# A change to a kernel

A Trainium2 kernel in raw Bass. Each change is traced through the code before it is run; then its result is given, and at the end why.

## The inputs

The reference program's inputs, by name, type and shape:

~~~text
x: float32 [8, 256, 128]
ctx_1024: float32 [8, 64, 128]
L0_attn_W_Q: float32 [16, 64, 128]
L0_attn_W_K: float32 [16, 64, 128]
L0_attn_W_V: float32 [16, 64, 128]
L0_attn_W_O: float32 [16, 128, 64]
L0_xattn_Wq: float32 [128, 128]
L0_xattn_bq: float32 [128]
L0_xattn_Wk: float32 [128, 128]
L0_xattn_bk: float32 [128]
L0_xattn_Wv: float32 [128, 128]
L0_xattn_bv: float32 [128]
L0_xattn_Wo: float32 [128, 128]
L0_xattn_bo: float32 [128]
L0_ffn_router_w: float32 [128, 14]
L0_ffn_rms_w: float32 [14, 128]
L0_ffn_w1: float32 [14, 128, 256]
L0_ffn_w2: float32 [14, 256, 128]
L0_ffn_rms_w_s: float32 [2, 128]
L0_ffn_w1_s: float32 [2, 128, 256]
L0_ffn_w2_s: float32 [2, 256, 128]
L1_attn_W_q: float32 [512, 128]
L1_attn_W_k: float32 [512, 128]
L1_attn_W_v: float32 [128, 128]
L1_attn_W_alpha_w: float32 [512, 128]
L1_attn_W_alpha_b: float32 [512]
L1_attn_W_o: float32 [128, 128]
L1_xattn_Wq: float32 [128, 128]
L1_ffn_router_w: float32 [64, 128]
L1_ffn_e_bias: float32 [64]
L1_ffn_Wg: float32 [64, 128, 64]
L1_ffn_Wu: float32 [64, 128, 64]
L1_ffn_Wd: float32 [64, 64, 128]
L1_ffn_SWg: float32 [128, 128]
L1_ffn_SWu: float32 [128, 128]
L1_ffn_SWd: float32 [128, 128]
~~~

## The kernel

This version passes the check below. Parts that the changes do not touch are left out, as marked.

~~~python
import math
from contextlib import ExitStack
import numpy as np
import concourse.bass as bass
from concourse import mybir
from concourse.alu_op_type import AluOpType as ALU
ACT = mybir.ActivationFunctionType
AX = mybir.AxisListType
F32 = mybir.dt.float32
F32R = mybir.dt.float32r
I32 = mybir.dt.int32
U32 = mybir.dt.uint32
F16 = mybir.dt.float16
ds = bass.ds
B, S, D = 8, 256, 128
N = B * S
T = N // 128
SC = 64
CH = 512
NC_ = N // CH
H0, DH = 16, 64
PAIRS = H0 // 2
# ... lines 23 to 33 left out
def decoder_program(nc, a, out):
# ... lines 35 to 38 left out
    ctx = ExitStack()
# ... lines 40 to 63 stand in the diff
        "coef_out": ("split_out1", B * SPLITS // 4 * 16),
# ... lines 65 to 76 left out
        "diag_done": ("q_done", 4),
# ... lines 78 to 83 stand in the diff
    }
    def sem(name):
        name = COUNTS_ON[name][0] if name in COUNTS_ON else name
        if name not in sems:
            sems[name] = ctx.enter_context(nc.semaphore(name))
        return sems[name]
    def on(name, n):
        return COUNTS_ON[name][1] + n
    def sb(name, shape, dt=F32, scope=ctx):
        return scope.enter_context(nc.sbuf_tensor(name, shape, dt))
    with ctx:
        PS = ctx.enter_context(nc.psum_tensor("PS", [128, 8 * CH], F32))
        def bank(n, w=CH, k=1):
            return PS[:, n * CH:n * CH + (k - 1) * CH + w]
        Xp = sb("Xp", [128, (B + 1) * S])
        X = Xp[:, S:].rearrange("p (t d) -> p t d", d=D)
# ... lines 100 to 155 left out
        R = H1 * S
        r0b = [keep[:, n * R:n * R + R] for n in range(2)]
# ... lines 158 to 169 stand in the diff
        Ul = sb("Ul", [128, CH], F32R, sa)
        mn = sb("mn", [128, 2, 4], F32, sa)
        ls = sb("ls", [128, 2, 4], F32, sa)
# ... lines 173 to 179 stand in the diff
        cv = sb("cv", [128, 4, 128], F32, cx)
# ... lines 181 to 184 left out
        wraw.close()
        WR = [sb(f"WR{k}", [128, 2 * HID], F32, sa) for k in range(2)]
        WS = [sb(f"WS{k}", [128, 4 * HID], F32R, sa) for k in range(2)]
        sa.close()
# ... lines 189 to 341 left out
        def scores(par, q):
            r, h = q // 2, q % 2
# ... lines 344 to 352 stand in the diff
            return slice(start, start + n) if isinstance(start, int) else ds(start, n)
# ... lines 354 to 357 left out
        STEPS = 2 * PAIRS
        def tiles(c):
            return range(4 * c, 4 * c + 4)
        def turn(n, c):
            return NC_ * n + c + (B - NC_ if n > 2 else 0)
        def ln_stats(dve, n, c, src=None):
# ... lines 364 to 369 left out
            if n == 1:
                dve.wait_ge(sem("ln_ag"), turn(n, c) + 1)
                dve.tensor_scalar(msx[:, tiles(c).start:tiles(c).stop], mv[:, tiles(c).start:tiles(c).stop, 1],
                                  1.0 + RMS_EPS, RMS_EPS * LN_EPS, ALU.mult, ALU.add)
            ln_shift(dve, turn(n, c), slice(4 * c, 4 * c + 4))
# ... lines 375 to 378 left out
        def ln_factors(pool, n, c):
            cc, k = slice(2 * c, 2 * c + 2) if n == 2 else slice(4 * c, 4 * c + 4), turn(n, c)
# ... lines 381 to 384 left out
        def ln_norm(act, n, c, src=None):
            act.wait_ge(sem("ln_factor"), 2 * turn(n, c) + 2)
# ... lines 387 to 396 left out
        def ln_hi(act, n, c):
            act.wait_ge(sem("ln_T"), turn(n, c) + 1)
            act.activation(XTh[:, c * CH:c * CH + CH], ln_bank(n, c), ACT.Copy).then_inc(sem("ln_hi"), 1)
        def ln_lo(dve, n, c):
            dve.wait_ge(sem("ln_hi"), turn(n, c) + 1)
            dve.tensor_tensor(XTl[:, c * CH:c * CH + CH], ln_bank(n, c), XTh[:, c * CH:c * CH + CH].bitcast(F32),
                              ALU.subtract).then_inc(sem("ln_lo"), 1)
# ... lines 404 to 411 left out
        def half(x, h):
            return x[:, h * HALF:h * HALF + HALF]
        def later(x, h):
            return half(x, h).rearrange("p (h t) -> p h t", t=S)[:, :, 1:]
# ... lines 416 to 425 left out
        def in_turn(first, second, behind):
            for c in range(NC_ + behind):
                if c < NC_:
                    first(c)
                if c >= behind:
# ... lines 431 to 445 stand in the diff
                              ("ebias", ebias), ("wsh", wsh)):
                sp.dma_start(dst[tuple([slice(None)] * len(dst.shape))], a[name]).then_inc(sem("l1_in"), 16)
            flat = lambda x, e: x[cols(e, 1), :, :].rearrange("o p n -> p (o n)")
# ... lines 449 to 454 left out
            def split_out(i, m):
                q, r = m // 3, m % 3
                if r < 2:
                    sp.dma_start(flat(w3s, i * 8 + 2 * q + r), WS[m % 2][:, 0:768].bitcast(F32)).then_inc(sem(f"split_out{m % 2}"), 16)
# ... lines 459 to 465 stand in the diff
                    raw_in(i, m)
# ... lines 467 to 501 left out
            def gates_in(j, s, half):
                for e in range(2):
                    cc = slice(half * 2 * CH, half * 2 * CH + 2 * CH)
                    sp.dma_start(GW[s][64 * e:64 * e + 64, cc],
                                 coef[cols(j * 2 + e, 1), cc].to_broadcast([64, 2 * CH])).then_inc(sem(f"gates_in{s}{half}"), 16)
# ... lines 507 to 520 left out
            def next_gates(j, s, more):
                for half in range(2):
                    sp.wait_ge(sem("fh_done"), j * 4 + 2 * half - 5)
# ... lines 524 to 537 left out
            for r in range(2):
                sp.wait_ge(sem("last_rows"), on("last_rows", 2 * r + 2))
                tt = slice(T - 4 + 2 * r, T - 2 + 2 * r)
# ... lines 541 to 543 left out
        def _(pool):
# ... lines 545 to 559 left out
            pool.affine_select(out=blockones[:, :], in_=blockones[:, :], compare_op=ALU.is_ge, fill=0.0,
# ... lines 561 to 568 stand in the diff
            pool.tensor_tensor(kn[:, :], kn[:, :], neghalf[:, 0:B], ALU.pow).then_inc(sem("ctx_pool"), 1)
            def divide(g, k):
                slot, par = (k - 1) % 4, (k - 1) % 2
                pool.wait_ge(sem("rl_done"), g + 1)
                for r, w in ((0, 128), (1, 256)):
                    v = P[:, slot, 256 * r:256 * r + 2 * w].rearrange("p (h c) -> p h c", h=2)
                    f = rl[:, par, 2 * r:2 * r + 2].rearrange("p (h o) -> p h o", o=1).to_broadcast([128, 2, w])
# ... lines 576 to 580 left out
            def split_rest(i, m, raw, w):
                pool.wait_ge(sem("w_rounded"), i * SPLITS + m + 1)
                pool.tensor_tensor(WS[m % 2][:, w:2 * w], raw, WS[m % 2][:, 0:w].bitcast(F32), ALU.subtract).then_inc(sem("split_done"), 1)
            def split_step(i, k):
# ... lines 585 to 592 left out
                elif r == 2:
                    pool.wait_ge(sem(f"split_out{m % 2}"), i * SPLITS // 2 * 16 + m // 2 * 16)
                    pool.tensor_tensor(WS[m % 2][:, 0:HID].bitcast(F32), WR[m % 2][:, 0:HID],
                                       rw[:, cols(i * 4 + q, 1)].to_broadcast([128, HID]), ALU.mult).then_inc(sem("w_rounded"), 1)
# ... lines 597 to 600 left out
            with pool.Fori(0, B // 2) as i:
                for k in range(STEPS):
# ... lines 603 to 626 left out
            for c in range(NC_):
                cc = slice(4 * c, 4 * c + 4)
                pool.wait_ge(sem("ln_mv"), turn(1, c) + 1)
# ... lines 630 to 708 left out
            halves = (slice(0, 8), slice(8, 16))
# ... lines 710 to 713 left out
            def shared_rest(c):
                pool.wait_ge(sem("sh_hh"), on("sh_hh", c + 1))
                if c >= 2:
                    pool.wait_ge(sem("sh_down"), on("sh_down", c - 1))
                pool.tensor_tensor(FHL[:, c % 2, :], FH[:, c % 2, :], FHH[:, c % 2, :].bitcast(F32), ALU.subtract).then_inc(sem("sh_hl"), 1)
# ... lines 719 to 726 left out
            for h, tt in enumerate(halves):
                pool.wait_ge(sem("f_step"), F_GROUPS + h)
# ... lines 729 to 735 stand in the diff
                early_product(k)
# ... lines 737 to 740 left out
            for h, tt in enumerate(halves):
                pool.wait_ge(sem("f_hi"), h + 1)
                pool.tensor_tensor(GI1[:, tt, 64:128], FM[:, tt, :], GI1[:, tt, 0:64].bitcast(F32), ALU.subtract).then_inc(sem("gates_split"), 1)
# ... lines 744 to 747 left out
        @block.scalar
# ... lines 749 to 769 stand in the diff
                src = bank(2 + b % 2)[:, b // 2 * 128:b // 2 * 128 + 128]
                act.activation(G2[:, b, :], src, ACT.Copy, scale=kn[:, b:b + 1]).then_inc(sem("ctx_act"), 1)
            def exps(g, k):
                par, slot = (k - 1) % 2, (k - 1) % 4
                for q in range(4):
                    c, w = piece(q)
                    act.wait_ge(sem("masked"), g * 4 + q + 1)
                    last = act.activation(P[:, slot, c:c + w], P[:, slot, c:c + w], ACT.Exp, scale=-1.0,
                                          bias=mn[:, par, q:q + 1], accum_out=ls[:, par, q:q + 1])
                last.then_inc(sem("exp_done"), 1)
            with act.Fori(0, B // 2) as i:
                for k in range(STEPS):
                    g = i * STEPS + k
# ... lines 783 to 791 stand in the diff
            in_turn(lambda c: ln_norm(act, 0, c), lambda c: ln_hi(act, 0, c), 1)
# ... lines 793 to 795 left out
            for c in range(NC_):
                act.wait_ge(sem("q_pe"), NC_ + c + 1)
                act.activation(RQ[:, c * CH:c * CH + CH], bank(c), ACT.Ln, scale=float(DX)).then_inc(sem("q_act"), 1)
            for c in range(NC_):
                act.wait_ge(sem("q_act"), NC_ + c + 1)
                act.activation(RQ[:, c * CH:c * CH + CH], RQ[:, c * CH:c * CH + CH], ACT.Exp, scale=-0.5).then_inc(sem("q_act"), 1)
            act.wait_ge(sem("ctx_pe"), CTX_PE["ke_ready"])
            act.activation(kTe[:, :], bank(0), ACT.Copy).then_inc(sem("ctx_act"), 1)
            act.wait_ge(sem("ctx_pe"), CTX_PE["ve_ready"])
            act.activation(vE[:, :, :], bank(1, CH, 2)[0:64, :].rearrange("p (b d) -> p b d", b=B), ACT.Copy).then_inc(sem("ctx_act"), 1)
            act.wait_ge(sem("ctx_pe"), CTX_PE["kk_ready"])
            act.activation(KK[:, :], bank(3), ACT.Copy, scale=1.0 / math.sqrt(D)).then_inc(sem("ctx_act"), 1)
            def scaled_rows(c):
                act.wait_ge(sem("rms"), 2 * c + 2)
                for t in tiles(c):
                    act.activation(XS[:, t, :], X[:, t, :], ACT.Identity, scale=rsx[:, t:t + 1], bias=nbx[:, t:t + 1]).then_inc(sem("xs_done"), 1)
            def scaled_T(c):
                act.wait_ge(sem("ln_T"), NC_ + c + 1)
                act.activation(XTs[:, c * CH:c * CH + CH], bank(c), ACT.Copy).then_inc(sem("ln_hi"), 1)
# ... lines 815 to 823 left out
            def shared_sum(c):
                act.wait_ge(sem("down_done"), 4 * c + 4 if c >= 2 else 8)
                act.activation(OT[:, c * CH:c * CH + CH], bank(c), ACT.Copy).then_inc(sem("sums_out"), 1)
            for n in range(8):
# ... lines 828 to 831 left out
                if n % 2 == 0:
                    act.wait_ge(sem("ln_factor"), 2 * turn(1, n // 2) + 2)
                if n == 4:
                    act.wait_ge(sem("xs_late"), 8)
                for t in (2 * n, 2 * n + 1):
                    act.activation(X[:, t, :], X[:, t, :], ACT.Identity, scale=rs[:, t:t + 1], bias=nb[:, t:t + 1]).then_inc(sem("ln_x"), 1)
            def slot_silu(j):
                act.wait_ge(sem("hs_ready"), on("hs_ready", j + 1))
                if j >= 2:
                    act.wait_ge(sem("ht_ready"), on("ht_ready", j - 1))
                act.activation(hS[j % 2][:, :], slot_h, ACT.Silu).then_inc(sem("hs_done"), 1)
            def slot_out(j):
                act.wait_ge(sem("yt_ready"), on("yt_ready", j + 1))
                if j >= RING:
                    act.wait_ge(sem(f"ys_out{j % RING}"), on(f"ys_out{j % RING}", j // RING * 16))
                act.activation(Y[j % RING][:, :], slot_y, ACT.Copy).then_inc(sem("yt_done"), 1)
# ... lines 848 to 861 left out
            def pair_norm(b):
                act.wait_ge(sem("ln_factor"), 2 * turn(2, b) + 2)
                for t in pair(b):
                    act.activation(X[:, t, :], part(sum2(b), t) if b else X[:, t, :], ACT.Identity, scale=rs[:, t:t + 1], bias=nb[:, t:t + 1]).then_inc(sem("ln_x"), 1)
            def pair_hi(b):
                act.wait_ge(sem("ln_T"), turn(2, b) + 1)
                act.activation(XTh[:, b * S:b * S + S], XT2, ACT.Copy).then_inc(sem("ln_hi"), 1)
            def query_and_decay(t):
# ... lines 870 to 878 left out
                act.activation(QS[:, p, :], QB, ACT.Copy, scale=1.0 / math.sqrt(64)).then_inc(sem("qs_done"), 1)
# ... lines 880 to 925 left out
            for g in range(B):
# ... lines 927 to 942 left out
                act.activation(half(dfb[g % 2], 1), state_input(1), ACT.Abs, scale=2.0).then_inc(sem("abs_done"), 1)
                if g == 0:
                    decay_in(1, bank(3))
            def rows_T(c):
                act.wait_ge(sem("ln_T"), turn(3, c) + 1)
                act.activation(XTf[:, c * CH:c * CH + CH], ln_bank(3, c), ACT.Copy).then_inc(sem("ln_hi"), 1)
# ... lines 949 to 958 left out
            for c in range(NC_):
                act.wait_ge(sem("e_pe"), c + 1)
                act.activation(PE_T[:, c * CH:c * CH + CH], bank(c)[0:64, :], ACT.Copy).then_inc(sem("e_act"), 1)
            in_turn(lambda c: ln_norm(act, 4, c), lambda c: ln_hi(act, 4, c), 1)
            for c in range(NC_):
                act.wait_ge(sem("router_T"), c + 1)
                act.activation(FL[:, c * CH:c * CH + CH], bank(4 + c)[0:64, :], ACT.Copy).then_inc(sem("router_out"), 1)
                if c % 2:
                    h = c // 2
                    act.wait_ge(sem("logits_T"), NC_ + h + 1)
                    act.activation(SCo[:, 8 * h:8 * h + 8, :], bank(4 + h).rearrange("p (t e) -> p t e", e=E1), ACT.Exp,
                                   scale=-1.0).then_inc(sem("f_exp"), 1)
            def early_out(k):
# ... lines 972 to 978 left out
                act.activation(UE[k], bank(5 if k < 14 else 6), ACT.Copy).then_inc(sem("ft_done"), 1)
            for c in range(NC_):
# ... lines 981 to 987 left out
                if c >= 2:
                    act.wait_ge(sem("sh_down"), on("sh_down", c - 1))
                act.activation(FHH[:, c % 2, :], FH[:, c % 2, :], ACT.Copy).then_inc(sem("sh_hh"), 1)
            for h in range(2):
                act.wait_ge(sem("f_step"), F_STEPS - 1 + h)
                act.activation(GI1[:, 8 * h:8 * h + 8, 0:64], FM[:, 8 * h:8 * h + 8, :], ACT.Copy).then_inc(sem("f_hi"), 1)
            for c in range(NC_):
                act.wait_ge(sem("gates_T"), c + 1)
                act.activation(SELT1[:, c * CH:c * CH + CH], bank(GATE_BANKS[c]), ACT.Copy).then_inc(sem("gates_out"), 1)
            def coef_out(c):
                act.wait_ge(sem("gates_T"), NC_ + c + 1)
                act.activation(FL[:, c * CH:c * CH + CH], bank(4 + c % 2 * 2)[0:64, :], ACT.Copy).then_inc(sem("coef_T"), 1)
            def round_f(U, k):
                act.wait_ge(sem("fh_done"), U + 1)
                act.activation(FHH[:, (k - 1) % 4, :], FH[:, (k - 1) % 4, :], ACT.Copy).then_inc(sem("fhh_done"), 1)
            act.wait_ge(sem("sh_down"), on("sh_down", NC_))
# ... lines 1004 to 1016 left out
            def final_sum(c):
                act.wait_ge(sem("fdown_done"), E1 * 2 + 7 + c)
                act.activation(OT1[:, c * CH:c * CH + CH], bank(c), ACT.Copy).then_inc(sem("sums_out"), 1)
# ... lines 1020 to 1027 left out
        def _(dve):
            dve.wait_ge(sem("consts"), 7)
            dve.memset(sel2[:, 64:72].bitcast(F32), 0.0)
            dve.tensor_tensor(sel2[:, 0:64], ident[:, 0:64], ident[:, 64:128], ALU.add).then_inc(sem("sel2_done"), 1)
            dve.tensor_reduce(halfones[:, :], ident[:, :].rearrange("p (a c) -> p a c", a=2), AX.X, ALU.add).then_inc(sem("halves"), 1)
# ... lines 1033 to 1042 stand in the diff
            dve.tensor_tensor(ck[:, :, :], by_head(0), bias(0, 4), ALU.add).then_inc(sem("ctx_dve"), 1)
            dve.wait_ge(sem("ctx_act"), CTX_ACT["ck_exp"])
            dve.tensor_scalar(ce[:, :, :], ce[:, :, :], 1.0, -1.0, ALU.min, ALU.add).then_inc(sem("ctx_dve"), 1)
            dve.wait_ge(sem("ctx_dve"), CTX_DVE["ck_neg"])
# ... lines 1047 to 1054 stand in the diff
            dve.tensor_tensor(GBT[:, :, :], bank(0, CH, 2).rearrange("p (b d) -> p b d", b=B),
                              blockones[:, :].rearrange("p (o d) -> p o d", o=1).to_broadcast([128, B, 128]),
                              ALU.mult).then_inc(sem("ctx_dve"), 1)
            def split_x(b, slot):
                dve.tensor_tensor(xl[slot][:, :], xall[:, ds(b * S, S)] if not isinstance(b, int) else xall[:, b * S:b * S + S],
                                  xh[slot][:, :].bitcast(F32), ALU.subtract).then_inc(sem("xl_done"), 1)
# ... lines 1061 to 1068 stand in the diff
            dve.wait_ge(sem("consts"), 7)
            dve.tensor_copy(wrh[:, 0:E0R], wr_in[:, :]).then_inc(sem("ctx_dve"), 1)
            dve.wait_ge(sem("ctx_dve"), CTX_DVE["wr_split"] - 1)
            dve.tensor_tensor(wrl[:, 0:E0R], wr_in[:, :], wrh[:, 0:E0R].bitcast(F32), ALU.subtract).then_inc(sem("ctx_dve"), 1)
            dve.wait_ge(sem("ctx_act"), CTX_ACT["g2_done"])
            dve.memset(bank(2, CH, 2), 0.0).then_inc(sem("s_ready"), 1)
            dve.wait_ge(sem("x_in"), 16)
            def mask_and_max(g, k):
                par, slot = (k - 1) % 2, (k - 1) % 4
                dve.wait_ge(sem("s_ready"), g + 1)
                dve.memset(scratch[:, 5:6], 0.0)
                for q in range(4):
                    c, w = piece(q)
                    dve.tensor_tensor_reduce(out=P[:, slot, c:c + w], in0=scores(par, q), in1=cmask[:, 256 - w:256],
                                             scale=1.0, scalar=3e38, op0=ALU.add, op1=ALU.min,
                                             accum_out=mn[:, par, q:q + 1]).then_inc(sem("masked"), 1)
            def invert(g, k):
                par = (k - 1) % 2
                dve.wait_ge(sem("exp_done"), g + 1)
                dve.reciprocal(rl[:, par, :], ls[:, par, :]).then_inc(sem("rl_done"), 1)
# ... lines 1089 to 1096 stand in the diff
                for k in range(STEPS):
                    g = i * STEPS + k
# ... lines 1099 to 1120 stand in the diff
                ln_lo(dve, 0, c)
            for c in range(NC_):
                cc = slice(c * CH, c * CH + CH)
# ... lines 1124 to 1139 left out
            dve.tensor_tensor(abr[32:33, :], abias[:, :], abr[0:1, :].bitcast(F32), ALU.subtract).then_inc(sem("l1_split"), 1)
            dve.tensor_tensor(wr1l[:, 0:E1], wr1_in[:, :], wr1h[:, 0:E1].bitcast(F32), ALU.subtract).then_inc(sem("l1_split"), 1)
            dve.tensor_tensor(wdl[:, :], wd_in[:, :], wdh[:, :].bitcast(F32), ALU.subtract).then_inc(sem("l1_split"), 1)
            dve.tensor_scalar(wo1e[:, :], wo1[:, :], EPS / 2, None, ALU.mult)
            dve.tensor_tensor(wshl[:, :], wsh[:, :], wshh[:, :].bitcast(F32), ALU.subtract).then_inc(sem("l1_split"), 1)
            for c in range(NC_):
                cc = slice(c * CH, c * CH + CH)
# ... lines 1147 to 1176 left out
            def choose(c):
# ... lines 1178 to 1191 left out
                dve.tensor_scalar(by_tile(chosen[:, :, cc]), RP[:, cc, 0:E0R], 2.9e38, None, ALU.is_ge).then_inc(sem("chosen_done"), 1)
# ... lines 1193 to 1309 left out
                    dve.wait_ge(sem("ht_ready"), on("ht_ready", i - 1))
                    if i >= 4:
                        dve.wait_ge(sem("yt_ready"), on("yt_ready", i - 3))
# ... lines 1313 to 1515 left out
            def last_norm():
                dve.wait_ge(sem("ln_factor"), 2 * turn(3, 3) + 2)
# ... lines 1518 to 1555 left out
            def shared_hidden(c):
                dve.wait_ge(sem("sh_u"), on("sh_u", c + 1))
# ... lines 1558 to 1600 left out
            def rest_f(U, k):
                dve.wait_ge(sem("fhh_done"), U + 1)
                dve.tensor_tensor(FHL[:, (k - 1) % 4, :], FH[:, (k - 1) % 4, :], FHH[:, (k - 1) % 4, :].bitcast(F32),
                                  ALU.subtract).then_inc(sem("fhl_done"), 1)
            dve.wait_ge(sem("sh_hl"), on("sh_hl", NC_))
            dve.wait_ge(sem("sh_hh"), on("sh_hh", NC_))
# ... lines 1607 to 1613 stand in the diff
            with dve.Fori(2, E1 // 4) as i:
# ... lines 1615 to 1628 left out
            dve.wait_ge(sem("ln_factor"), 2 * turn(5, NC_ - 1) + 2)
# ... lines 1630 to 1632 left out
        def _(pe):
            def mm3(dst, l, r, start=True, stop=True, skip=False):
                pe.matmul(dst, l[0], r[0], start=start, stop=False, skip_group_check=skip)
# ... lines 1636 to 1649 stand in the diff
                fold(n)
            pe.wait_ge(sem("ctx_in"), 64)
            pe.wait_ge(sem("consts"), 7)
            for n in range(2):
                for p in range(4):
# ... lines 1655 to 1662 stand in the diff
                last = pe.matmul(bank(2)[:, 2 * p:2 * p + 2], csq[:, p, :], halfones[:, :], start=True, stop=True)
# ... lines 1664 to 1666 left out
            for b in range(B):
                r = slice(b % 2 * 64, b % 2 * 64 + 64)
# ... lines 1669 to 1677 left out
            def project_u(g, k):
                b, p = k // PAIRS, k % PAIRS
                for h in range(2):
                    w = slice((2 * p + h) * 128, (2 * p + h) * 128 + 128)
                    last = mm3(UB[:, h * S:h * S + S], (Mh[:, w], Ml[:, w]), (xh[b][:, :], xl[b][:, :]))
                last.then_inc(sem("u_ready"), 1)
            def transposes(g, k):
                slot = (k - 2) % 4
                pe.wait_ge(sem("norm_done"), g + 1)
                pe.wait_ge(sem("pt_done"), g + 1)
                for h in range(2):
# ... lines 1689 to 1708 stand in the diff
                    g = i * STEPS + k
                    b = k // PAIRS
# ... lines 1711 to 1734 stand in the diff
                mm3(bank(4 + c), (wqh[:, :], wql[:, :]), (XTh[:, cc], XTl[:, cc])).then_inc(sem("q_pe"), 1)
# ... lines 1736 to 1748 left out
            for c in range(NC_):
                pe.wait_ge(sem("q_done"), c + 1)
                for t in tiles(c):
                    dst = bank(4 + c)[:, t % 4 * 128:t % 4 * 128 + 128]
                    last = pe.matmul(dst, Q[:, t * 128:t * 128 + 128], G2[:, t // 2, :], start=True, stop=True)
# ... lines 1754 to 1778 left out
            def shared_up(n):
# ... lines 1780 to 1782 left out
                else:
                    pe.wait_ge(sem("chosen_done"), on("chosen_done", n + 1))
                if n == 8:
                    pe.wait_ge(sem("xt_done"), on("xt_done", NT))
                    pe.wait_ge(sem("hs_done"), on("hs_done", NT))
                pe.matmul(bank(4 + m), WS0[:, e, m * 128:m * 128 + 128], XTs[:, c * CH:c * CH + CH],
                          start=True, stop=True).then_inc(sem("up_ready"), 1)
            def shared_out(n):
                c, e, m = n // 4, n // 2 % 2, n % 2
                pe.wait_ge(sem("sg_done"), n + 1)
                pe.matmul(bank(c), WS0[:, e, HID + m * 128:HID + m * 128 + 128], Hf[:, n % 4, :],
                          start=n % 4 == 0, stop=n % 4 == 3, skip_group_check=True).then_inc(sem("down_done"), 1)
# ... lines 1795 to 1799 left out
            def ranks():
                pe.wait_ge(sem("chosen_done"), on("chosen_done", NC_))
# ... lines 1802 to 1835 left out
                    pe.wait_ge(sem("hs_done"), on("hs_done", j))
                pe.matmul(slot_h, xTs[j % 2][:, :], W1E[:, ds(e, HID)], start=True, stop=True).then_inc(sem("hs_ready"), 1)
            def hidden_T(j):
                pe.wait_ge(sem("hs_done"), on("hs_done", j + 1))
# ... lines 1840 to 1842 left out
                pe.transpose(slot_hT[:, 128:256], hS[j % 2][:, 128:256], ident[:, :]).then_inc(sem("ht_ready"), 1)
# ... lines 1844 to 1849 left out
                last.then_inc(sem("yt_ready"), 1)
# ... lines 1851 to 2095 left out
                    start=False, skip=True).then_inc(sem("sh_down"), 1)
# ... lines 2097 to 2110 left out
            for c in range(NC_):
# ... lines 2112 to 2114 left out
                mm3(bank(6), (wshh[:, 0:128], wshl[:, 0:128]), (XTh[:, cc], XTl[:, cc])).then_inc(sem("sh_g"), 1)
                if c:
                    pe.wait_ge(sem("sh_h"), on("sh_h", c))
                mm3(bank(7), (wshh[:, 128:256], wshl[:, 128:256]), (XTh[:, cc], XTl[:, cc])).then_inc(sem("sh_u"), 1)
# ... lines 2119 to 2141 left out
            def gate_weights(k):
# ... lines 2143 to 2147 left out
                pe.matmul(bank(GATE_BANKS[k % 2]), fsel[s][:, :, :].rearrange("p e i -> p (e i)"), SELT1[:, c * CH:c * CH + CH],
                          start=True, stop=True).then_inc(sem("fgb_ready"), 1)
# ... lines 2150 to 2164 left out
            def expert_unit(i, k):
# ... lines 2166 to 2169 left out
                mm3(bank(4 + k % 2), *gate_product(k)).then_inc(sem("g_ready"), 1)
                pe.wait_ge(sem("fh_done"), U)
                mm3(bank(6 + k % 2), *up_product(k)).then_inc(sem("fu_ready"), 1)
# ... lines 2173 to 2192 left out
def host_layout(v):
    f = np.ascontiguousarray
    x, c = v["x"].reshape(N, D), v["ctx_1024"].reshape(B * SC, D)
    tiles = lambda m: m.reshape(-1, 128, m.shape[-1]).transpose(1, 0, 2)
    lay = lambda *m: np.stack(m, axis=1)
    rows = lambda m: m.reshape(2, 2, 4, DH, D).transpose(1, 3, 0, 2, 4).reshape(128, PAIRS, D)
    both = lambda n: np.concatenate([v["L0_ffn_" + n + "_s"], v["L0_ffn_" + n]])
# ... lines 2200 to 2206 stand in the diff
        "wr0": v["L0_ffn_router_w"], "rw": both("rms_w").T,
        "w12": np.concatenate([both("w1"), both("w2").reshape(E0, 2, 128, D).transpose(0, 2, 1, 3).reshape(E0, 128, HID)], axis=2),
# ... lines 2209 to 2213 left out
        "w3": np.concatenate([v["L1_ffn_" + n].reshape(E1 // 2, 2, D, I1).transpose(0, 2, 1, 3).reshape(E1 // 2, D, 128)
                              for n in ("Wg", "Wu")] + [v["L1_ffn_Wd"].reshape(E1 // 2, 128, D)], axis=2),
    }.items()}
def kernel(**inputs):
# ... lines 2218 to 2223 left out
    out = nc.dram_tensor("out", (128, T, D), F32, kind="ExternalOutput").ap()
    decoder_program(nc, drams, out)
    got = run_bass_kernel_spmd(nc, [{"in_" + k: m for k, m in arrays.items()}], core_ids=[0])
    return got.results[0]["out"].transpose(1, 0, 2).reshape(B, S, D)
~~~

## The check

Each version is built for the chip and then run in the instruction-level simulator with its race detector on. The run must end, and the outputs must be finite and agree with the reference within bounds. A version can fail by a data race, a semaphore race, a deadlock, NaN or inf, wrong values, a read of memory that it has not written, or a refusal by the build. The simulator fills memory that was never written with NaN and refuses most reads of bytes that still belong to an earlier tile.

## Change 1, to the kernel above

~~~diff
--- before.py
+++ after.py
@@ -40,24 +40,24 @@
     sems = {}
     COUNTS_ON = {
         "sh_g": ("u_ready", B * PAIRS),
-        "sh_u": ("vo_ready", B * PAIRS),
+        "sh_u": ("vo_ready", B * PAIRS // 2),
         "sh_sg": ("u_hi", B * PAIRS),
         "sh_h": ("u_lo", B * PAIRS),
         "sh_hh": ("exp_done", B * PAIRS + 1),
         "sh_hl": ("rl_done", B * PAIRS + 1),
-        "sh_down": ("pv_done", B * PAIRS + 3),
+        "sh_down": ("pv_done", B * PAIRS // 2 + 2),
         "xt_ready": ("t_ready", B * PAIRS + 2),
         "hs_ready": ("s_ready", B * PAIRS + 1),
-        "ht_ready": ("fold", 8),
+        "ht_ready": ("fold", 4),
         "xt_done": ("pt_done", B * PAIRS + 3),
         "ht_done": ("masked", 4 * (B * PAIRS + 1)),
-        "hs_done": ("vo_done", B * PAIRS + 1),
+        "hs_done": ("vo_done", B * PAIRS // 2 + 1),
         "yt_done": ("xh_done", B + 1),
         "hot_done": ("xl_done", B + 1),
-        "chosen_done": ("fold_lo", 8),
+        "chosen_done": ("fold_lo", 6),
         "route_consts": ("norm_done", B * PAIRS + 2),
         "route_init": ("split_done", B // 2 * SPLITS + 2),
-        "yt_ready": ("fold_hi", 8),
+        "yt_ready": ("fold_hi", 6),
         "xs_out": ("raw_in0", B * SPLITS // 4 * 16),
         "we_in": ("raw_in1", B * SPLITS // 4 * 16),
         "decay_out": ("split_out0", B * SPLITS // 4 * 16),
@@ -78,6 +78,8 @@
         "rank_ready": ("consts", 8),
         "last_rows": ("lg_exp", 1),
         "ys_out0": ("ctx_in", 64),
+        "fgb_ready": ("z_ready", B * PAIRS // 2 + 3),
+        "f_mask": ("z_out", B * PAIRS // 2 + 3),
         "ys_out1": ("w_vo_in", 32),
         "ys_out2": ("w_qk_in", 32),
         "ys_out3": ("l1_in", 16 * 7),
@@ -158,12 +160,15 @@
         sa = ExitStack()
         Mh = sb("Mh", [128, H0 * 128], F32R, sa)
         Ml = sb("Ml", [128, H0 * 128], F32R, sa)
-        NVh = sb("NVh", [128, H0 * 128], F32R, sa)
-        NVl = sb("NVl", [128, H0 * 128], F32R, sa)
+        wv = sb("wv", [128, H0 * DH], F32, sa)
+        wvh = sb("wvh", [128, H0 * DH], F32R, sa)
+        wvl = sb("wvl", [128, H0 * DH], F32R, sa)
+        wo = sb("wo", [128, PAIRS, 128], F32, sa)
         xall = sb("xall", [128, (B + 1) * S], F32, sa)
         xh = [sb(f"xh{k}", [128, S], F32R, sa) for k in range(2)]
         xl = [sb(f"xl{k}", [128, S], F32R, sa) for k in range(2)]
-        VO = sb("VO", [128, 2, H0, 128], F32, sa)
+        V = sb("V", [128, 2, H0 * DH], F32, sa)
+        ZT = sb("ZT", [128, 2, S], F32, sa)
         P = sb("P", [128, 4, 768], F32, sa)
         PT = sb("PT", [128, 2, 2, 384], F32, sa)
         Uh = sb("Uh", [128, CH], F32R, sa)
@@ -173,7 +178,7 @@
         rl = sb("rl", [128, 2, 4], F32, sa)
         rw = sb("rw", [128, E0], F32, sa)
         wraw = ExitStack()
-        w64 = {n: sb("w64" + n, [128, PAIRS, 128], F32, wraw) for n in "qkvo"}
+        w64 = {n: sb("w64" + n, [128, PAIRS, 128], F32, wraw) for n in "qk"}
         cx = ExitStack()
         ce = sb("ce", [128, 4, 128], F32, cx)
         ck = sb("ck", [128, 4, 128], F32, cx)
@@ -344,9 +349,9 @@
             c = (2 * par + r) * CH + h * (128 if r == 0 else 256)
             return PS[:, c:c + (128 if r == 0 else 256)]
         PTP = bank(4, CH, 2).rearrange("p (a c) -> p a c", a=2)[:, :, 0:384]
-        UB, OB = bank(6), bank(7)
+        UB, OB, ZB = bank(6), bank(7), bank(0)
         def fold_bank(n):
-            return bank(4 + n % 4)
+            return bank(4 + n)
         def bias(n, w):
             return brow[:, n * 128:n * 128 + 128].rearrange("p (o d) -> p o d", o=1).to_broadcast([128, w, 128])
         def cols(start, n):
@@ -431,15 +436,15 @@
                     second(c - behind)
         @block.sync
         def _(sp):
-            for n in "vo":
-                sp.dma_start(w64[n][:, :, :], a["w64" + n]).then_inc(sem("w_vo_in"), 16)
+            for n in "qk":
+                sp.dma_start(w64[n][:, :, :], a["w64" + n]).then_inc(sem("w_qk_in"), 16)
             sp.dma_start(ctxT[:, :], a["ctxT"]).then_inc(sem("ctx_in"), 16)
             sp.dma_start(wx[:, :, :], a["wx"]).then_inc(sem("ctx_in"), 16)
             sp.dma_start(brow[:, :], a["brow"]).then_inc(sem("ctx_in"), 16)
             sp.dma_start(bq[:, :], a["bq"]).then_inc(sem("ctx_in"), 16)
-            for n in "qk":
-                sp.dma_start(w64[n][:, :, :], a["w64" + n]).then_inc(sem("w_qk_in"), 16)
             sp.dma_start(xall[:, 0:N], a["xT"]).then_inc(sem("xT_in"), 16)
+            sp.dma_start(wv[:, :], a["wv"]).then_inc(sem("w_vo_in"), 16)
+            sp.dma_start(wo[:, :, :], a["wo"]).then_inc(sem("w_vo_in"), 16)
             sp.dma_start(X, a["x"]).then_inc(sem("x_in"), 16)
             sp.dma_start(wr_in[:, :], a["wr0"]).then_inc(sem("wr_in"), 16)
             for name, dst in (("wd", wd_in), ("abias", abias), ("wo1", wo1), ("wqe", wqe), ("wr1", wr1_in),
@@ -459,7 +464,7 @@
                 else:
                     sp.dma_start(flat(w12f, i * 4 + q), WS[m % 2][:, 0:2 * HID].bitcast(F32)).then_inc(sem(f"split_out{m % 2}"), 16)
             sp.dma_start(rw[:, :], a["rw"]).then_inc(sem("rw_in"), 16)
-            sp.wait_ge(sem("fold"), 8)
+            sp.wait_ge(sem("fold"), 4)
             with sp.Fori(0, B // 2) as i:
                 for m in range(SPLITS):
                     sp.wait_ge(sem("split_done"), i * SPLITS + m + 1)
@@ -561,8 +566,8 @@
                                base=DX - 1, pattern=[[DX, HX], [0, DX]], channel_multiplier=-1).then_inc(sem("consts"), 1)
             pool.memset(xall[:, N:], 0.0).then_inc(sem("consts"), 1)
             pool.memset(P[:, 2, :], 0.0).then_inc(sem("norm_done"), 1)
-            pool.memset(PT[:, 1, :, :], 0.0).then_inc(sem("pt_done"), 1)
-            pool.memset(VO[:, :, :, :], 0.0).then_inc(sem("vo_done"), 1)
+            pool.memset(PT[:, :, :, :], 0.0).then_inc(sem("pt_done"), 1)
+            pool.memset(V[:, :, :], 0.0).then_inc(sem("vo_done"), 1)
             pool.wait_ge(sem("ctx_dve"), CTX_DVE["ck_done"])
             pool.tensor_tensor(csq[:, :, :], ck[:, :, :], ck[:, :, :], ALU.mult).then_inc(sem("ctx_pool"), 1)
             pool.wait_ge(sem("ctx_dve"), CTX_DVE["kn_sum"])
@@ -729,7 +734,7 @@
                 g8 = lambda x: x[:, tt, :].rearrange("p t (g e) -> p (t g) e", e=8)
                 pool.tensor_tensor(g8(FM), g8(SF), gm[:, tt, :].rearrange("p t (g o) -> p (t g) o", o=1)
                                    .to_broadcast([128, 64, 8]), ALU.mult).then_inc(sem("f_mask"), 1)
-                pool.wait_ge(sem("f_mask"), h + 1)
+                pool.wait_ge(sem("f_mask"), on("f_mask", h + 1))
                 pool.tensor_tensor(FM[:, tt, :], FM[:, tt, :], zero[:, 0:1].rearrange("p (t o) -> p t o", o=1)
                                    .to_broadcast([128, 8, E1]), ALU.add).then_inc(sem("f_pool"), 1)
             for k in range(6, 10):
@@ -749,21 +754,23 @@
         def _(act):
             def fold_high(n):
                 act.wait_ge(sem("fold"), n + 1)
-                dst = (NVh if n < 4 else Mh)[:, n % 4 * CH:n % 4 * CH + CH]
-                act.activation(dst, fold_bank(n), ACT.Copy, scale=1.0 if n < 4 else -1.0 / math.sqrt(DH)).then_inc(sem("fold_hi"), 1)
+                act.activation(Mh[:, n * CH:n * CH + CH], fold_bank(n), ACT.Copy, scale=-1.0 / math.sqrt(DH)).then_inc(sem("fold_hi"), 1)
+            def value_high(n):
+                act.wait_ge(sem("w_vo_in"), 32)
+                act.activation(wvh[:, n * CH:n * CH + CH], wv[:, n * CH:n * CH + CH], ACT.Copy).then_inc(sem("fold_hi"), 1)
             for n in range(4):
                 fold_high(n)
             act.wait_ge(sem("ctx_dve"), CTX_DVE["ck_biased"])
             act.activation(ce[:, :, :], ck[:, :, :], ACT.Exp).then_inc(sem("ctx_act"), 1)
             act.activation(wqh[:, :], wx[:, 3, :], ACT.Copy).then_inc(sem("ctx_act"), 1)
-            for n in range(4, 8):
-                fold_high(n)
             def split_x(b, slot):
                 act.activation(xh[slot][:, :], xall[:, ds(b * S, S)] if not isinstance(b, int) else xall[:, b * S:b * S + S],
                                ACT.Copy).then_inc(sem("xh_done"), 1)
             act.wait_ge(sem("xT_in"), 16)
             act.wait_ge(sem("consts"), 8)
             split_x(0, 0)
+            for n in range(2):
+                value_high(n)
             act.wait_ge(sem("ctx_pool"), CTX_POOL["kn_done"])
             act.wait_ge(sem("ctx_pe"), CTX_PE["g2_ready"])
             for b in range(B):
@@ -783,9 +790,10 @@
                     act.wait_ge(sem("u_ready"), g + 1)
                     act.activation(Uh[:, :], UB, ACT.Copy).then_inc(sem("u_hi"), 1)
                     exps(g, k)
-                    act.wait_ge(sem("vo_ready"), g + 1)
-                    t, q4 = k % 2, k % 8 // 2
-                    act.activation(VO[:, t, 4 * q4:4 * q4 + 4, :], UB, ACT.Copy).then_inc(sem("vo_done"), 1)
+                    if k % 2:
+                        t, half_ = k // 2 % 2, k // 4 % 2
+                        act.wait_ge(sem("vo_ready"), i * (STEPS // 2) + k // 2 + 1)
+                        act.activation(V[:, t, half_ * CH:half_ * CH + CH], UB, ACT.Copy).then_inc(sem("vo_done"), 1)
                     if k in (4, 12):
                         split_x(i * 2 + (1 if k == 4 else 2), 1 if k == 4 else 0)
             exps(B * PAIRS, 0)
@@ -1033,10 +1041,13 @@
             by_head = lambda n: bank(n).rearrange("p (a d) -> p a d", a=4)
             def fold_rest(n):
                 dve.wait_ge(sem("fold_hi"), n + 1)
-                cols = slice(n % 4 * CH, n % 4 * CH + CH)
-                hi, lo = (NVh, NVl) if n < 4 else (Mh, Ml)
-                dve.scalar_tensor_tensor(lo[:, cols], fold_bank(n), 1.0 if n < 4 else -1.0 / math.sqrt(DH),
-                                         hi[:, cols].bitcast(F32), ALU.mult, ALU.subtract).then_inc(sem("fold_lo"), 1)
+                cols = slice(n * CH, n * CH + CH)
+                dve.scalar_tensor_tensor(Ml[:, cols], fold_bank(n), -1.0 / math.sqrt(DH),
+                                         Mh[:, cols].bitcast(F32), ALU.mult, ALU.subtract).then_inc(sem("fold_lo"), 1)
+            def value_low(n):
+                cols = slice(n * CH, n * CH + CH)
+                dve.wait_ge(sem("fold_hi"), 4 + n + 1)
+                dve.tensor_tensor(wvl[:, cols], wv[:, cols], wvh[:, cols].bitcast(F32), ALU.subtract).then_inc(sem("fold_lo"), 1)
             for n in range(4):
                 fold_rest(n)
             dve.wait_ge(sem("ctx_pe"), CTX_PE["ck_ready"])
@@ -1047,8 +1058,6 @@
             dve.tensor_tensor(ck[:, :, :], ck[:, :, :], ce[:, :, :], ALU.max).then_inc(sem("ctx_dve"), 1)
             dve.wait_ge(sem("ctx_pe"), CTX_PE["cv_ready"])
             dve.tensor_tensor(cv[:, :, :], by_head(1), bias(1, 4), ALU.add).then_inc(sem("ctx_dve"), 1)
-            for n in range(4, 8):
-                fold_rest(n)
             dve.wait_ge(sem("ctx_pe"), CTX_PE["kn_ready"])
             dve.tensor_scalar(kn[:, :], bank(2, B), float(S), None, ALU.mult).then_inc(sem("ctx_dve"), 1)
             dve.wait_ge(sem("ctx_pe"), CTX_PE["gt_ready"])
@@ -1061,8 +1070,10 @@
             dve.wait_ge(sem("xh_done"), 1)
             split_x(0, 0)
             dve.memset(Xp[:, 0:S], 0.0)
-            dve.wait_ge(sem("fold_lo"), 8)
+            dve.wait_ge(sem("fold_lo"), 4)
             dve.memset(bank(7), 0.0).then_inc(sem("acc_free"), 1)
+            for n in range(2):
+                value_low(n)
             dve.wait_ge(sem("ctx_act"), CTX_ACT["wq_hi"])
             dve.tensor_tensor(wql[:, :], wx[:, 3, :], wqh[:, :].bitcast(F32), ALU.subtract).then_inc(sem("ctx_dve"), 1)
             dve.wait_ge(sem("wr_in"), 16)
@@ -1089,8 +1100,11 @@
             def copy_pt(g, k):
                 dve.wait_ge(sem("t_ready"), g + 1)
                 dve.tensor_copy(PT[:, k % 2, :, :], PTP).then_inc(sem("pt_done"), 1)
-            def add_out(b, g):
-                dve.wait_ge(sem("pv_done"), g + 1)
+            def copy_z(n, units=slice(0, 2)):
+                dve.wait_ge(sem("z_ready"), n)
+                dve.tensor_copy(ZT[:, units, :], ZB.rearrange("p (u s) -> p u s", u=2)[:, units, :]).then_inc(sem("z_out"), 1)
+            def add_out(b, n):
+                dve.wait_ge(sem("pv_done"), n)
                 x = Xp[:, ds(b * S, S)] if not isinstance(b, int) else Xp[:, b * S:b * S + S]
                 dve.tensor_tensor(x, x, OB[:, 0:256], ALU.add).then_inc(sem("acc_free"), 1)
             with dve.Fori(0, B // 2) as i:
@@ -1099,22 +1113,32 @@
                     mask_and_max(g, k)
                     dve.wait_ge(sem("u_hi"), g + 1)
                     dve.tensor_tensor(Ul[:, :], UB, Uh[:, :].bitcast(F32), ALU.subtract).then_inc(sem("u_lo"), 1)
-                    copy_pt(g, k)
-                    if k in (2, 10):
-                        add_out(i * 2 + k // 8, g)
-                    invert(g, k)
+                    if k % 2:
+                        copy_pt(g, k)
+                        if k in (3, 11):
+                            add_out(i * 2 + k // 8, i * (STEPS // 2) + k // 2 + 1)
+                        invert(g, k)
+                    else:
+                        copy_z(i * (STEPS // 2) + k // 2 + 1)
+                        invert(g, k)
+                        copy_pt(g, k)
                     if k in (4, 12):
                         dve.wait_ge(sem("xh_done"), i * 2 + (2 if k == 4 else 3))
                         split_x(i * 2 + (1 if k == 4 else 2), 1 if k == 4 else 0)
             G = B * PAIRS
             mask_and_max(G, 0)
+            copy_z(G // 2 + 1)
             copy_pt(G, 0)
             invert(G, 0)
-            copy_pt(G + 1, 1)
+            copy_z(G // 2 + 2, slice(0, 1))
             for c in range(3):
+                if c == 1:
+                    copy_pt(G + 1, 1)
+                if c == 2:
+                    copy_z(G // 2 + 3, slice(1, 2))
                 dve.wait_ge(sem("acc_free"), 2 * c + 4)
                 ln_stats(dve, 0, c)
-            add_out(B, G + 2)
+            add_out(B, G // 2 + 2)
             dve.wait_ge(sem("acc_free"), B + 2)
             ln_stats(dve, 0, 3)
             for c in range(NC_):
@@ -1607,7 +1631,7 @@
             dve.wait_ge(sem("sh_down"), on("sh_down", NC_))
             for k in range(16):
                 dve.wait_ge(sem("f_early"), k + 1)
-                dve.wait_ge(sem("fgb_ready"), k + 1)
+                dve.wait_ge(sem("fgb_ready"), on("fgb_ready", k + 1))
                 dve.tensor_tensor(FH[:, k % 4, :], SG[k], bank(GATE_BANKS[k % 2]), ALU.mult).then_inc(sem("fh_done"), 1)
                 if k:
                     rest_f(k, k)
@@ -1636,14 +1660,11 @@
                 pe.matmul(dst, l[0], r[1], start=False, stop=False, skip_group_check=skip)
                 return pe.matmul(dst, l[1], r[0], start=False, stop=stop, skip_group_check=skip)
             def fold(n):
-                pe.wait_ge(sem("w_vo_in" if n < 4 else "w_qk_in"), 32)
-                if n >= 4:
-                    pe.wait_ge(sem("fold_lo"), n - 2)
-                l, r = (w64["v"], w64["o"]) if n < 4 else (w64["q"], w64["k"])
+                pe.wait_ge(sem("w_qk_in"), 32)
                 for h in range(4):
                     for m in range(2):
-                        rows, p = slice(m * 64, m * 64 + 64), n % 4 // 2 * 4 + h
-                        last = pe.matmul(fold_bank(n + m)[:, h * 128:h * 128 + 128], l[rows, p, :], r[rows, p, :], start=True, stop=True)
+                        rows, p = slice(m * 64, m * 64 + 64), n // 2 * 4 + h
+                        last = pe.matmul(fold_bank(n + m)[:, h * 128:h * 128 + 128], w64["q"][rows, p, :], w64["k"][rows, p, :], start=True, stop=True)
                         if h == 3:
                             last.then_inc(sem("fold"), 1)
             for n in (0, 2):
@@ -1655,8 +1676,6 @@
                     dst = bank(n)[:, p * 128:p * 128 + 128]
                     last = pe.matmul(dst, ctxT[:, p * 128:p * 128 + 128], wx[:, n, :], start=True, stop=True)
                 last.then_inc(sem("ctx_pe"), 1)
-            for n in (4, 6):
-                fold(n)
             pe.wait_ge(sem("halves"), 1)
             pe.wait_ge(sem("ctx_pool"), CTX_POOL["ck_sq"])
             for p in range(4):
@@ -1689,20 +1708,30 @@
                     for j, c in enumerate((h * 128, 256 + h * 256, 384 + h * 256)):
                         last = pe.transpose(bank(4 + h)[:, j * 128:j * 128 + 128], P[:, slot, c:c + 128], ident[:, :])
                 last.then_inc(sem("t_ready"), 1)
-            def weighted_sums(g, k, turn=None):
-                p, par = (k - 3) % PAIRS, (k - 3) % 2
+            def head_values(g, k, units=(0, 1)):
                 pe.wait_ge(sem("pt_done"), g + 1)
-                if p == 0:
+                for blk in range(2):
+                    for u in units:
+                        p = (k - 4 + u) % PAIRS
+                        for h in range(2):
+                            dst = ZB[h * DH:h * DH + DH, u * S + blk * 128:u * S + S]
+                            col = (2 * p + h) * DH
+                            last = pe.matmul(dst, V[:, blk, col:col + DH], PT[:, u, h, 256 * blk:256 + 128 * blk],
+                                             start=blk == 0 and u == 0, stop=blk == 1, skip_group_check=True)
+                last.then_inc(sem("z_ready"), 1)
+            def heads_out(n, k, turn=None):
+                pe.wait_ge(sem("z_out"), n)
+                first = (k - 5) % PAIRS
+                if first == 0:
                     pe.wait_ge(sem("acc_free"), turn * 2 + k // PAIRS + 2)
-                for h in range(2):
-                    for dst, blk, half in ((0, 0, 0), (128, 1, 0), (128, 2, 1)):
-                        first = p == 0 and h == 0 and dst == 0
-                        last = pe.matmul(OB[:, dst:dst + 128], PT[:, par, h, blk * 128:blk * 128 + 128],
-                                         VO[:, half, 2 * p + h, :], start=first, stop=(p == PAIRS - 1 and h == 1),
-                                         skip_group_check=True)
+                for u in range(2):
+                    for r in range(2):
+                        last = pe.matmul(OB[:, r * 128:r * 128 + 128], ZT[:, u, r * 128:r * 128 + 128], wo[:, first + u, :],
+                                         start=first + u + r == 0, stop=first + u == PAIRS - 1, skip_group_check=True)
                 last.then_inc(sem("pv_done"), 1)
-            pe.wait_ge(sem("fold_lo"), 8)
+            pe.wait_ge(sem("fold_lo"), 6)
             pe.wait_ge(sem("consts"), 7)
+            pe.wait_ge(sem("w_vo_in"), 32)
             pe.wait_ge(sem("acc_free"), 1)
             with pe.Fori(0, B // 2) as i:
                 for k in range(STEPS):
@@ -1711,24 +1740,36 @@
                     if k % PAIRS == 0:
                         pe.wait_ge(sem("xl_done"), i * 2 + b + 1)
                         pe.wait_ge(sem("xh_done"), i * 2 + b + 1)
-                    pe.wait_ge(sem("vo_done"), g + 1)
+                    if k % 2 == 0:
+                        pe.wait_ge(sem("vo_done"), i * (STEPS // 2) + k // 2 + 1)
                     project_u(g, k)
-                    transposes(g, k)
-                    weighted_sums(g, k, i)
-                    pe.wait_ge(sem("u_lo"), g + 1)
-                    t, q4 = k % 2, k % 8 // 2
-                    mm3(UB, (xh[b][:, t * 128:t * 128 + 128], xl[b][:, t * 128:t * 128 + 128]),
-                        (NVh[:, q4 * CH:q4 * CH + CH], NVl[:, q4 * CH:q4 * CH + CH])).then_inc(sem("vo_ready"), 1)
+                    if k % 2:
+                        heads_out(i * (STEPS // 2) + k // 2 + 1, k, i)
+                        transposes(g, k)
+                        pe.wait_ge(sem("u_lo"), g + 1)
+                        t, half_ = k // 2 % 2, k // 4 % 2
+                        mm3(UB, (xh[b][:, t * 128:t * 128 + 128], xl[b][:, t * 128:t * 128 + 128]),
+                            (wvh[:, half_ * CH:half_ * CH + CH], wvl[:, half_ * CH:half_ * CH + CH])).then_inc(sem("vo_ready"), 1)
+                    else:
+                        head_values(g, k)
+                        transposes(g, k)
+                        pe.wait_ge(sem("u_lo"), g + 1)
                     par = k % 2
+                    mm3(bank(2 * par + 1), (xh[b][:, 128:256], xl[b][:, 128:256]), (Uh[:, :], Ul[:, :]))
+                    if par == 0:
+                        pe.wait_ge(sem("z_out"), i * (STEPS // 2) + k // 2 + 1)
                     mm3(bank(2 * par, 256), (xh[b][:, 0:128], xl[b][:, 0:128]),
                         (Uh[:, :].rearrange("p (h c) -> p h c", h=2)[:, :, 0:128],
-                         Ul[:, :].rearrange("p (h c) -> p h c", h=2)[:, :, 0:128]))
-                    mm3(bank(2 * par + 1), (xh[b][:, 128:256], xl[b][:, 128:256]),
-                        (Uh[:, :], Ul[:, :])).then_inc(sem("s_ready"), 1)
-            for k in range(3):
-                if k < 2:
-                    transposes(B * PAIRS + k, k)
-                weighted_sums(B * PAIRS + k, k)
+                         Ul[:, :].rearrange("p (h c) -> p h c", h=2)[:, :, 0:128])).then_inc(sem("s_ready"), 1)
+            G = B * PAIRS
+            pe.wait_ge(sem("vo_done"), G // 2 + 1)
+            head_values(G, 0)
+            transposes(G, 0)
+            heads_out(G // 2 + 1, 1)
+            head_values(G + 1, 2, (0,))
+            transposes(G + 1, 1)
+            head_values(G + 2, 2, (1,))
+            heads_out(G // 2 + 3, 3)
             def project_query(c):
                 cc = slice(c * CH, c * CH + CH)
                 pe.wait_ge(sem("ln_lo"), c + 1)
@@ -2200,7 +2241,8 @@
     return {k: f(m) for k, m in {
         "x": tiles(x), "xT": x.T, "ctxT": c.T,
         "w64q": rows(v["L0_attn_W_Q"]), "w64k": rows(v["L0_attn_W_K"]),
-        "w64v": rows(v["L0_attn_W_V"]), "w64o": rows(v["L0_attn_W_O"].transpose(0, 2, 1)),
+        "wv": v["L0_attn_W_V"].reshape(H0 * DH, D).T,
+        "wo": v["L0_attn_W_O"].transpose(0, 2, 1).reshape(PAIRS, 2 * DH, D).transpose(1, 0, 2),
         "wx": lay(*(v["L0_xattn_W" + n].T for n in "kvoq")),
         "brow": np.broadcast_to(np.concatenate([v["L0_xattn_b" + n] for n in "kvo"])[None], (128, 3 * 128)),
         "bq": v["L0_xattn_bq"][:, None],
~~~

### Trace

1. Hunks in order.
 - COUNTS_ON: new bases for vo_ready, pv_done, fold, vo_done, fold_lo and fold_hi; fgb_ready moves onto z_ready and f_mask onto z_out.
 - Buffers: NVh, NVl and VO go; wv, wvh, wvl, wo, V and ZT come; w64 keeps only q and k.
 - ZB is bank(0); fold_bank is 4+n.
 - sync: DMA order, and `wait_ge(sem("fold"), 4)`.
 - Pool: memsets of all of PT and of V; f_mask wait.
 - ACT: fold_high 4 times, value_high 2 times, V copied on odd k.
 - DVE: value_low, copy_z, add_out at k 3 and 11, new tail.
 - PE: head_values, heads_out, order of the score matmuls, new tail.
 - Host: wv and wo layouts.

2. Startup counts. fold: n=0,2 with m=0,1 gives 4. fold_hi is 4+2=6 and fold_lo is 4+2=6, which match yt_ready, chosen_done and ht_ready. `value_low` waits fold_hi 5 and 6, and ACT increments in order. PE waits fold_lo 6, which puts every read of banks 4 to 7 behind it, and w_vo_in 32 for wo. ACT reaches value_high after consts 8 and xT_in, neither of which needs DVE's later work. Closed.

3. Layout. Host `rows` puts head a*8+b*4+c at partition half b, pair slot a*4+c. The fold writes column block (n+m)*4+h, which is that head, so Mh stays in head order. wv has column head*64+dh; wo has partition h*64+dh of pair p. Head_values uses col=(2p+h)*64 and writes partitions h*64 up. Legal shapes: K=128, M=64, N=256 or 128, output starting at partition 0 or 64. PT columns 0:256 hold keys 0:128 for both query blocks and 256:384 hold keys 128:256 for the second block. The slices `256 * blk:256 + 128 * blk` give 0:256 and 256:384. Correct.

4. Pipeline index. Transposes at k handle pair k-2 and copy_pt puts it in PT slot k%2. At even k, slot 0 holds pair k-4 and slot 1 pair k-3, matching p=(k-4+u). `heads_out` at k=5 takes first=0, at 11 takes 6. add_out at k=11 with block i*2+1 waits pv_done i*8+6; heads_out at k=11 is the sixth of the trip. At k=3 it waits i*8+2. Matches.

5. V lifetime. Writes: k=1 (t0, half 0), 3 (t1, half 0), 5 and 7 (half 1). Pairs 0..3 are read at k=4 and 6, pairs 4..7 at 8 and 10; half 0 is rewritten at 9, half 1 at 13. PE at even k waits `vo_done` i*8+k//2+1, which is the initial 1 plus all earlier odd copies. The same wait protects UB before project_u. At odd k, UB was released by the preceding even step's u_lo wait. Closed.

6. Written bits of bank 0. Start is set only for blk 0, u 0, once per h, so each h clears its own two quadrants. u=1 then overwrites columns 256:512, and blk 1 accumulates on set bits. The Trainium skill's PSUM page gives clearing by bank and quadrant, so h=1 does not wipe h=0. In the tail, the unit (0,) call clears the whole bank and the unit (1,) call has no start: its bits are clear, so it overwrites, then accumulates for blk 1. Correct.

7. Does head_values collide with the mask reading bank 0? mask_and_max(g-1) at an odd step reads banks 0 and 1. PE at even g waits pt_done g+1 = 1 + copies 0..g-1, and copy_pt(g-1) follows that mask on DVE, strict FIFO. The score write of bank 0 waits z_out; bank 1 comes earlier but behind the same pt_done. Head_values(0) needs bank 0 free of GBT's read: `acc_free` 1 comes after it on DVE. Closed.

8. Cycles. Even k: DVE's copy_z needs head_values, which needs pt_done and `vo_done` of the previous step; PE's bank 0 scores need z_out, which copy_z gives before waiting on exp_done or t_ready. Odd k: heads_out waits z_out from the even step; copy_pt waits for transposes, which need norm_done of g-1; add_out needs pv_done, issued before the transposes. k=5 waits acc_free 2i+2, k=13 2i+3; add_out supplies them at 3 and 11. No cycle.

9. First trips. k=0: V and PT zero, Z zero. k=1: pairs 4,5 accumulate into bank 7, zeroed, from zero ZT. k=2: V half 1 zero, PT from P slot 2 (zero) and slot 3 (mask on zeroed banks 2,3). Finite, and block 0 of Xp takes the sum. No unwritten read.

10. Reuse hazards. ZT is rewritten after z_ready n, which follows heads_out n-1 on PE, whose matmuls complete in order. PT slot 0 is rewritten after t_ready, issued after head_values. OB is released through acc_free.

11. Tail, G=64. z_ready 33; copy_z(33); copy_pt(64) gives pt_done 66. heads_out(33) takes pairs 4,5. head_values(65, unit 0) waits 66, which is after copy_z(33), and takes pair 6. copy_z(34). transposes(65) needs norm_done 66, from the divide of G. copy_pt(65) gives 67; head_values(66, unit 1) waits 67, after copy_z(34), and takes pair 7. copy_z(35), heads_out(35) with first=6. pv_done=34, z_ready=z_out=35, vo_done=33, pt_done=67: all match the bases. acc_free is 9 before the last add_out, so waits 4, 6, 8 pass, and then 10.

12. f_mask and fgb_ready. The printed waits both use on(). Any other wait on these names is in left-out lines. Early gate products number 16, and the later units take gates through gates_in, so no other wait on fgb_ready is implied.

13. Space reuse. sa shrinks, but w64 falls from 16 to 8 KiB while WR (4 KiB) and WS (8 KiB) need 12. If the stack places them over w64, WS[1] reaches into ce and ck. Is the guard `fold` 4 enough? WR sits over w64q and WS[0] over w64k, both read only by fold. WS[1] is first written by Pool for m=1. Pool itself read ck for csq earlier in its queue, and waits kn_sum. PE's later ck reads precede gt_ready, hence DVE's rl_done 1, which Pool's divide(0) awaits. Whether m=1 comes after divide(0) is in left-out lines 603 to 626; with SPLITS spread over 16 steps that is likely, not proven. cv lies beyond the 12 KiB.

14. Later-phase buffers over sa: wo now stands where NVl's upper half stood and is read by the last heads_out. The place of that phase's early buffers is left out. XTh and XTl follow ln_T on PE and are safe.

15. Weighing: no printed line gives a fault. The riskiest new access is head_values writing bank 0, shared with the scores; `pe.wait_ge(sem("pt_done"), g + 1)` and the z_out wait close it. What remains is an overlay race through shifted addresses, in unseen lines. The forecast is a pass.

Verdict before the run: it passes the check (chance of passing: 77 in 100).

### Result

The version passed the check. It also gave the right result on a Trainium2 chip.

## Why change 1 passed

A near version failed with a data race:

~~~text
RaceCondition: Single-core race (core 0)
READ(V) without proper synchronization with prior op WRITE(V) which is Activation instruction #377, but this READ is only synchronized with Activation instructions through #372.
Prior Instruction I-1942 : ACT Activation wait:S[vo_ready]>=R[Activation_tmp_1939] out=[dt.float32@V_set+1536:[[2048, 128], [1, 512]]] in=[dt.float32@PS_set+3072:[[4096, 128], [1, 512]], 0, 1, 0] func=ActivationFunctionType.Copy  update:S[vo_done]++1
[cut]
~~~

From that version to this one:

~~~diff
--- before.py
+++ after.py
@@ -1763,4 +1763,5 @@
                          Ul[:, :].rearrange("p (h c) -> p h c", h=2)[:, :, 0:128])).then_inc(sem("s_ready"), 1)
             G = B * PAIRS
+            pe.wait_ge(sem("vo_done"), G // 2 + 1)
             head_values(G, 0)
             transposes(G, 0)
~~~

V is written by ACT at odd k and read by PE at even k. The weakest place is the drain after the loop, where the in-loop wait no longer runs. PE's last in-loop wait, at i=3, k=14, is `vo_done` 3*8+7+1 = 32: the initial Pool memset plus 31 copies. The copy at k=15 is the 33rd increment. It has t=1, half_=1, so it writes V columns 1024+512 = 1536 to 2047. `head_values(G, 0)` takes pairs 4 and 5, and its blk=1 matmuls read V[:, 1, 512:768], columns 1536 to 1791.

Its own `pt_done` wait does not cover that copy: on DVE, `copy_pt` of step 63 waits on `t_ready`, and the `exp_done` wait concerns work ACT issues before the V copy. `pe.wait_ge(sem("vo_done"), G // 2 + 1)`, that is 33, orders the read.

The near version lacks only this line. Its message names the write `V_set+1536` of 512 elements, updating `vo_done`, and a READ of V synchronized only through Activation #372, with the write at #377. The deciding rule, that a cross-engine read needs a wait that covers the producer's write, comes from the message; the Trainium skill's overview agrees that engines synchronize only through semaphores. The near version on a chip: not run.

The trace in hindsight. The forecast was right. Step 5 carries most of the verdict: it shows the `vo_done` wait at even k covers every earlier V copy inside the loop.

The tail is thinner. Step 11 recounts `pt_done`, `z_ready` and `pv_done` and gives "vo_done=33" only as a base, without tying it to the k=15 copy or to the wait before `head_values(G, 0)`. Step 15 names bank 0 as the riskiest access, while the near run shows the tail read of V.

Steps 12, 13 and 14 lean on left-out lines: other waits on `fgb_ready`, the order of m=1 against `divide(0)`, and early writers over `wo`. The simulator pass settles these for the checker; the one chip run gave right results.

To carry over. When a software-pipelined loop waits for a producer only on alternate steps, recount the first read after the loop: the last producer step may lie past the last in-loop wait and need its own wait with the final count.
